# A change to a kernel

A Trainium2 kernel in raw Bass. Each change is traced through the code before it is run; then its result is given, and at the end why.

## The inputs

From the reference program:

~~~python
kernel_name = 'mk_gnn_preln_d4_gnn_r8_eb46f0'
~~~

The reference program's inputs, by name, type and shape:

~~~text
x: float32 [12500, 32]
src: int32 [400000]
dst: int32 [400000]
edge_attr_10: float32 [400000, 10]
edge_attr_3: float32 [400000, 3]
edge_attr_32: float32 [400000, 32]
edge_attr_4: float32 [400000, 4]
edge_attr_8: float32 [400000, 8]
edge_weight: float32 [400000]
L0_gnn_eps: float32 [1]
L1_gnn_W1: float32 [10, 16]
L1_gnn_W2: float32 [16, 896]
L3_gnn_fc_w1: float32 [8, 256]
L3_gnn_fc_w2: float32 [256, 256]
~~~

## The kernel

This version passes the check below. Parts that the changes do not touch are left out, as marked.

~~~python
from contextlib import ExitStack
import concourse.bass as bass
from concourse import mybir
F32 = mybir.dt.float32
BF16 = mybir.dt.bfloat16
I32 = mybir.dt.int32
ALU = mybir.AluOpType
ACT = mybir.ActivationFunctionType
AX = mybir.AxisListType
N, D, E = 12500, 32, 400000
P = 128
T = 5
GE = P * T
G = E // GE
NP, NJ = 125, N // 125
EJ = E // NP
UNROLL = 4
PEEL = G - (G - 2 * UNROLL + 3) // UNROLL * UNROLL
TRASH = P
WIN = 32
# ... lines 21 to 33 left out
EMB_ROWS = (EMB1 + EMB3) * T
SPLIT = 3
SUM1, MSG1 = 64, 96
EPS = 1e-5
TANH_GAIN = 1.593
class Group:
    def __init__(self, base, i=None):
        self.base, self.i = base, i
    def slot(self, n):
        return self.base % n
    def times(self, per, more=0):
        at = per * self.base + more
        return at if self.i is None else self.i * (per * UNROLL) + at
    def turn(self, n):
        at = self.base // n
        return at if self.i is None else self.i * (UNROLL // n) + at
def wait_count(eng, sem, count):
    if isinstance(count, int) and count <= 0:
        return
    eng.wait_ge(sem, count)
# ... lines 54 to 65 left out
class Sems:
    def __init__(self, nc, prefix):
        self.nc, self.prefix, self.made = nc, prefix, {}
# ... lines 69 to 78 left out
        sb = lambda name, shape, dt=F32: ctx.enter_context(nc.sbuf_tensor(name, shape, dt))
        zeros = sb("zeros", [P, 2 * D])
        vec = sb("vec", [NP, EJ * 3])
# ... lines 82 to 160 left out
        sb = lambda name, shape, dt=F32: ctx.enter_context(nc.sbuf_tensor(f"L{layer}_{name}", shape, dt))
# ... lines 162 to 246 left out
def edge_pass(nc, a, layer):
# ... lines 248 to 251 left out
    width = {"e32": 32, "unit": 3, "weight": 1, "e4": 4}
    emb = {1: EMB1, 3: EMB3}.get(layer)
# ... lines 254 to 257 left out
    with ExitStack() as ctx:
        sem = a["sems"][layer]
        sb = lambda name, shape, dt=F32: ctx.enter_context(nc.sbuf_tensor(f"g{layer}_{name}", shape, dt))
        ps = lambda name, shape, dt=F32: ctx.enter_context(nc.psum_tensor(f"g{layer}_{name}", shape, dt))
        idx = {n: [sb(f"i_{n}{s}", [P, T], I32) for s in range(UNROLL)] for n in ("src", "dst")}
# ... lines 263 to 266 left out
        msg = [sb(f"msg{s}", [P, T, D]) for s in range(2)] if layer != 2 else got["dst"]
# ... lines 268 to 270 left out
        earlier = sb("earlier", [P, T, P])
        idxf = sb("idxf", [P, T])
        repeat = sb("repeat", [P, T])
        before = sb("before", [P, P])
# ... lines 275 to 277 left out
        gathered = [sem(f"gathered{s}") for s in range(2)]
        scattered = [sem(f"scattered{s}") for s in range(2)]
        v, load_used, got_used, same_ready, slot_ready, msg_ready, sum_ready, summed_ready, const, const2, weights_in, weights_ready = (
# ... lines 281 to 293 left out
        if layer == 1:
            w1 = sb("w1", [EMB1, HID1])
            w2_in = sb("w2_in", [HID1, 7, MUL1, OUT1])
            w2 = sb("w2", [HID1, 1024])
            vec_w = sb("vec_w", [HID1, MUL1, OUT1])
            vec_w_ready = sem("vec_w_ready")
            ht = [sb(f"ht{s}", [HID1, GE]) for s in range(2)]
# ... lines 301 to 310 left out
            p_h = ps("p_h", [HID1, 1024])
            p_w = [ps(f"p_w{s}", [P, 1024]) for s in range(2)]
        if layer == 3:
            w1 = sb("w1", [EMB3, HID3])
            w2_in = sb("w2_in", [P, 2, 4, MUL3, MUL3])
            w2 = sb("w2", [P, 2, 256])
            ht = [sb(f"ht{s}", [P, 2, GE]) for s in range(2)]
# ... lines 318 to 320 left out
            prods = sb("prods", [P, T, 128])
# ... lines 322 to 326 left out
            p_h = [ps(f"p_h{k}", [P, 1024]) for k in range(2)]
            p_w = ps("p_w", [P, 3 * 512])
        if emb:
            h_mm, ht_ready, w_mm, w_used, red_ready, gate_ready = (
                sem(n) for n in ("h_mm", "ht_ready", "w_mm", "w_used", "red_ready", "gate_ready"))
# ... lines 332 to 358 left out
        def _(pool):
# ... lines 360 to 367 left out
            def gather(g):
# ... lines 369 to 373 left out
                for n in gathers:
                    for t in range(T):
# ... lines 376 to 378 left out
                        ).then_inc(gathered[s2], 16)
# ... lines 380 to 399 left out
            for s in range(2):
                pool.wait_ge(scattered[s], SCATTERED * ((G + 1 - s) // 2))
        @block.vector
        def _(dve):
# ... lines 404 to 430 left out
            def body(g):
# ... lines 432 to 457 left out
                dve.wait_ge(gathered[s2], g.turn(2) * GATHERED + GATHERED)
                if layer == 0:
                    link(vec.tensor_add(got["src"][s2][:], got["src"][s2][:], attr["e32"][s][:]))
                    vec.tensor_scalar_max(msg[s2][:], got["src"][s2][:], 0.0).then_inc(msg_ready, 1)
                    dve.wait_ge(msg_ready, g.times(1, 1))
# ... lines 463 to 466 left out
                if layer == 1:
# ... lines 468 to 474 left out
                    for t in range(T):
                        b = (g.base * T + t) % 2
                        dve.wait_ge(w_mm, g.times(T, t + 1))
                        vec.tensor_mul(prod[:, t, :].rearrange("p (o u) -> p o u", u=32), p_w[b][:, 0:768].rearrange("p (o u) -> p o u", u=32),
                                       spread(u32[:, t, :], [P, 24, 32], 1))
                        vec.tensor_tensor(prodv[:, t, :].rearrange("p (k w u) -> p k w u", w=8, u=16),
                                          spread(p_w[b][:, 768:896].rearrange("p (w u) -> p w u", u=16), [P, 3, 8, 16], 1),
                                          spread(v16[:, t, :, :].rearrange("p u k -> p k u"), [P, 3, 8, 16], 2), ALU.mult
                                          ).then_inc(w_used, 1)
                    dve.wait_ge(w_used, g.times(T, T))
                    vec.tensor_reduce(red[:], prod[:].rearrange("p t (o u) -> p t o u", u=32), AX.X, ALU.add).then_inc(red_ready, 1)
# ... lines 486 to 495 left out
                    vec.tensor_scalar_mul(msg[s2][:, :, 8:32], vout[:].rearrange("p t w k -> p t (w k)"), 0.25).then_inc(msg_ready, 1)
                    dve.wait_ge(msg_ready, g.times(1, 1))
                    vec.sem_inc(got_used)
                    vec.sem_inc(load_used)
                if layer == 3:
# ... lines 501 to 506 left out
                    dve.wait_ge(w_mm, g.times(1, 1))
                    pw = p_w[:, 0:1280].rearrange("p (t c) -> p t c", c=256)
# ... lines 509 to 516 left out
                    ins.then_inc(w_used, 1)
                    dve.wait_ge(w_used, g.times(1, 1))
# ... lines 519 to 524 left out
                    vec.tensor_add(msg[s2][:, :, 8:32].rearrange("p t (w k) -> p t w k", k=3), vout[:],
                                   rv[:].rearrange("p (t k) w -> p t w k", k=3)).then_inc(msg_ready, 1)
                    dve.wait_ge(msg_ready, g.times(1, 1))
# ... lines 528 to 535 left out
        def _(pe):
            def sum_repeats(g):
                s2 = g.slot(2)
                pe.wait_ge(same_ready, g.times(1, 1))
                if layer == 2:
                    pe.wait_ge(gathered[s2], g.turn(2) * GATHERED + GATHERED)
                else:
                    pe.wait_ge(msg_ready, g.times(1, 1))
# ... lines 544 to 551 left out
            def body(g):
                s, s2 = g.slot(UNROLL), g.slot(2)
                if layer == 1:
                    pe.wait_ge(loaded[s], g.turn(UNROLL) * LOADS + LOADS)
                    wait_count(pe, ht_ready, g.times(1))
# ... lines 557 to 559 left out
                    last.then_inc(h_mm, 1)
                    pe.wait_ge(ht_ready, g.times(1, 1))
                    for t in range(T):
# ... lines 563 to 565 left out
                        wait_count(pe, w_used, g.times(T, t - 1))
# ... lines 567 to 569 left out
                        last.then_inc(w_mm, 1)
                elif layer == 3:
                    pe.wait_ge(loaded[s], g.turn(UNROLL) * LOADS + LOADS)
                    wait_count(pe, ht_ready, g.times(1))
# ... lines 574 to 577 left out
                    last.then_inc(h_mm, 1)
                    if g.base >= 1:
                        sum_repeats(Group(g.base - 1, g.i))
                    pe.wait_ge(ht_ready, g.times(1, 1))
                    wait_count(pe, w_used, g.times(1))
# ... lines 583 to 586 left out
                    last.then_inc(w_mm, 1)
                else:
                    sum_repeats(g)
            if emb:
# ... lines 591 to 595 left out
            if emb:
                sum_repeats(Group(G - 1))
# ... lines 598 to 601 left out
        def _(act):
# ... lines 603 to 608 left out
            def body(g):
                s2 = g.slot(2)
                if layer == 1:
                    act.wait_ge(h_mm, g.times(1, 1))
                    wait_count(act, w_mm, g.times(T, -T))
                    nc.scalar.activation(ht[s2][:], p_h[:, 0:GE], ACT.Relu,
                                         scale=0.2 ** 0.5 / 4.0).then_inc(ht_ready, 1)
# ... lines 616 to 618 left out
                    wait_count(act, msg_ready, g.times(1, -1))
                    nc.scalar.activation(gate[s2][:], red[:, :, 0:16], ACT.Tanh, scale=1.0 / 32 ** 0.5).then_inc(gate_ready, 1)
                elif layer == 3:
                    act.wait_ge(h_mm, g.times(1, 1))
                    wait_count(act, w_mm, g.times(1, -1))
                    for k in range(2):
                        last = nc.scalar.activation(ht[s2][:, k, :], p_h[k][:, 0:GE], ACT.Relu,
                                                    scale=0.5 / 16.0 * (1.0 / 128.0) ** 0.5 / (E / N) ** 0.5)
                    last.then_inc(ht_ready, 1)
                    if g.base >= 1:
                        copy_sums(Group(g.base - 1, g.i))
                else:
                    copy_sums(g)
# ... lines 632 to 639 stand in the diff
    for step in range(WARM):
        body(plain(step))
    with eng.Fori(0, (G - WARM) // UNROLL) as i:
        for c in range(UNROLL):
            body(lambda k, c=c: Group(WARM + c - k, i))
    for step in range(G, G + DEPTH):
        body(plain(step))
assert (G - WARM) % UNROLL == 0 and WARM > DEPTH + UNROLL
def done(eng, sem, g):
    eng.wait_ge(sem, g.times(1, 1))
def free(eng, sem, g, slots):
    wait_count(eng, sem, g.times(1, 1 - slots))
# ... lines 652 to 656 left out
def window_setup(nc, a):
    with ExitStack() as ctx:
        sem = Sems(nc, "win")
        sb = lambda name, shape, dt=F32: ctx.enter_context(nc.sbuf_tensor(f"win_{name}", shape, dt))
        GP = G // NP
        dst = sb("dst", [NP, GP, GE], I32)
        row = sb("row", [NP, GP, GE], I32)
# ... lines 664 to 666 left out
        negrel = sb("negrel", [NP, GP, GE])
        rel_row = sb("rel_row", [NP, GP, GE], BF16)
        spans = sb("spans", [1, G])
# ... lines 670 to 690 left out
        def _(dve):
# ... lines 692 to 694 left out
            vec.tensor_reduce(low[:], dst[:], AX.X, ALU.min).then_inc(v, 1)
            vec.tensor_reduce(high[:], dst[:], AX.X, ALU.max).then_inc(v, 1)
# ... lines 697 to 699 left out
            vec.tensor_tensor(negrel[:], spread(low[:], [NP, GP, GE], 2), dst[:], ALU.subtract).then_inc(v, 1)
            vec.tensor_tensor(rel_row[:], row[:], spread(low[:], [NP, GP, GE], 2), ALU.subtract).then_inc(v, 1)
            dve.wait_ge(back, 32)
            vec.tensor_reduce(a["widest"][:], spans[:], AX.X, ALU.max).then_inc(widest_ready, 1)
    sem.clear()
def pair_setup(nc, a):
    CHUNKS, BLOCKS = 10, PAIRS // NP // 10
    PIECES = ((0, 2), (2, 4), (4, BLOCKS))
    GATHERED = 16 * BLOCKS
    with ExitStack() as ctx:
        sem = Sems(nc, "pair")
        sb, ps = tensors(nc, ctx, "pair")
# ... lines 712 to 788 left out
        def _(dve):
# ... lines 790 to 802 left out
            def search(c):
                dve.wait_ge(heads_in[c % 2], (c // 2 + 1) * GATHERED)
                link(vec.tensor_tensor(under[:], heads[c % 2][:], spread(node[:, blocks(c)], [NP, BLOCKS, HEADS], 2), ALU.is_lt))
                vec.tensor_reduce(place[:, blocks(c)], under[:], AX.X, ALU.add).then_inc(counted, 1)
# ... lines 807 to 811 left out
            def columns(c):
# ... lines 813 to 828 left out
                vec.scalar_tensor_tensor(row_f[s][:], inside[:], -float(OUTSIDE), row_f[s][:], ALU.mult, ALU.add).then_inc(split_ready, 1)
# ... lines 830 to 835 left out
            vec.tensor_reduce(total[:], count[:], AX.X, ALU.add).then_inc(total_ready, 1)
# ... lines 837 to 863 left out
def window_sums(nc, a, layer):
    with ExitStack() as ctx:
        sem = a["sems"][layer]
        PARTS, PJ = 4, NJ // 4
        p_all = ctx.enter_context(nc.psum_tensor(f"f{layer}_sums", [NP, NJ * D], F32)) if layer != 1 else None
# ... lines 869 to 874 left out
        rows = D if layer != 2 else 3 * D
        nodes = a["acc_t"][:, 0:N].rearrange("d (p j) -> d p j", j=NJ)
        @block.tensor
        def _(pe):
# ... lines 879 to 883 left out
            for c in range(PARTS):
                if c >= 2:
                    pe.wait_ge(taken, c - 1)
                for j in range(PJ):
                    bank, at = j // 7, j % 7 * 64
# ... lines 889 to 891 left out
            for c in range(PARTS):
                pe.wait_ge(taken, PARTS - 1 + c if c < 2 else PARTS + c - 1)
                for j in range(PJ):
                    bank, at = j // 16, j % 16 * D
# ... lines 896 to 899 left out
        def _(dve):
            vec = nc.vector
            if layer != 1:
                dve.wait_ge(turned, 1)
                vec.tensor_copy(a["sums_sb"][:], p_all[:]).then_inc(copied, 1)
# ... lines 905 to 908 left out
            for c in range(PARTS):
# ... lines 910 to 918 left out
                vec.tensor_reduce(mixed_sum[c % 2][:], mix[c % 2][:].rearrange("p j k (w u) -> p j k w u", u=8), AX.X, ALU.add).then_inc(mixed, 1)
                dve.wait_ge(mixed, c + 1)
                vec.tensor_copy(sums[:, c * PJ:(c + 1) * PJ, 8:D].rearrange("p j (w k) -> p j k w", k=3), mixed_sum[c % 2][:]).then_inc(copied, 1)
            for c in range(PARTS):
# ... lines 923 to 925 left out
                for bank in range(2):
                    j0, j1 = 16 * bank, min(16 * bank + 16, PJ)
                    own = p_part[:, c % 2, bank, 0:(j1 - j0) * D].rearrange("p (j d) -> p j d", d=D)
# ... lines 929 to 933 left out
def table_sums(nc, a, layer):
    with ExitStack() as ctx:
# ... lines 936 to 940 left out
        def _(sp):
            for t in range(T):
                sp.dma_start(parts[t][:], a["acc"][layer][t][0:N, :].rearrange("(p j) d -> p (j d)", p=NP)).then_inc(sums_in, 16)
# ... lines 944 to 949 left out
def clear_tables(nc, a, layer):
    with ExitStack() as ctx:
# ... lines 952 to 956 left out
        def _(pool):
            pool.memset(zeros[:], 0.0).then_inc(zeroed, 1)
        @block.sync
        def _(sp):
            sp.wait_ge(zeroed, 1)
            for rows in a["acc"][layer]:
                sp.dma_start(rows[0:N, :].rearrange("(p r) d -> p (r d)", p=NP), zeros[0:NP, :]).then_inc(zero_out, 16)
# ... lines 964 to 974 stand in the diff
        dist = self.dist[g.slot(2)]
        free(act, self.hot_ready, g, 2)
        for t in range(T):
# ... lines 978 to 999 stand in the diff
def window_pass_0(nc, a):
    LOADS, GATHERED = 16 * 3, 16 * T
    PIECES = ((0, 2), (2, 4), (4, 5))
# ... lines 1003 to 1009 stand in the diff
        rows = [sb(f"rows{s}", [P, T, D]) for s in range(UNROLL)]
        msg = [sb(f"msg{s}", [P, T, D]) for s in range(2)]
        pair = [sb(f"pair{s}", [P, PAIRS_G, 2]) for s in range(UNROLL)]
        hot_row = [sb(f"hot_row{s}", [P, PAIRS_G, P], BF16) for s in range(2)]
        hot_lo = [sb(f"hot_lo{s}", [P, PAIRS_G, SRC_LO], BF16) for s in range(2)]
        counts = [sb(f"counts{s}", [P, PAIRS_G, SRC_LO], BF16) for s in range(UNROLL)]
        emb = [sb(f"emb{s}", [EMB_ROWS, P]) for s in range(UNROLL)]
# ... lines 1017 to 1021 left out
        p_deg = ps("p_deg", [P, SRC_LO])
        p_count = ps("p_count", [P, 5, 512])
        p_iota = ps("p_iota", [P, P + SRC_LO])
        loaded = [sem(f"loaded{s}") for s in range(UNROLL)]
        idx_in = [sem(f"idx_in{s}") for s in range(UNROLL)]
        gathered = [sem(f"gathered{s}") for s in range(UNROLL)]
# ... lines 1028 to 1031 left out
        iota_ready, pair_hot_ready, count_mm, count_moved, added, msg_ready, zero_ready, deg_ready, deg_moved, deg_turned, deg_copied, deg_out = (
            sem(n) for n in ("iota_ready", "pair_hot_ready", "count_mm", "count_moved", "added", "msg_ready", "zero_ready",
# ... lines 1034 to 1036 left out
        def _(sp):
            def step(at):
                if g := at(0):
                    s, k = g.slot(UNROLL), g.times(1)
                    fetched(sp, gathered, g, GATHERED, UNROLL)
                    sp.nop(nofuse=True)
                    sp.dma_start(idx[s][:], pick(a["src"], k)).then_inc(idx_in[s], 16)
                    free(sp, msg_ready, g, UNROLL)
                    free(sp, w.hot_ready, g, UNROLL)
# ... lines 1046 to 1049 left out
                    sp.dma_start(emb[s][:], pick(a["emb_pack"], k)).then_inc(emb_in[s], 16)
# ... lines 1051 to 1060 left out
            for s in range(UNROLL):
                sp.wait_ge(stored[s], 32 * ((G + UNROLL - 1 - s) // UNROLL))
                sp.wait_ge(emb_out[s], 32 * ((G + UNROLL - 1 - s) // UNROLL))
# ... lines 1064 to 1076 left out
        def _(dve):
# ... lines 1078 to 1080 left out
            def step(at):
                if g := at(1):
# ... lines 1083 to 1087 left out
                    vec.tensor_copy(emb_parts[s][:, 0, :], emb[s][:]).then_inc(emb_high, 1)
# ... lines 1089 to 1092 left out
                    vec.tensor_sub(emb_rest[:], emb[s][:], emb_parts[s][:, 0, :]).then_inc(emb_left, 1)
# ... lines 1094 to 1098 left out
                    vec.tensor_add(rows[s][:], rows[s][:], edge[s][:]).then_inc(added, 1)
# ... lines 1100 to 1102 left out
                    vec.tensor_scalar_max(msg[s2][:], rows[s][:], 0.0).then_inc(msg_ready, 1)
# ... lines 1104 to 1111 left out
        def _(act):
            def step(at):
# ... lines 1114 to 1122 left out
                if g := at(2):
# ... lines 1124 to 1126 left out
                    for layer, rows in EMB.items():
                        act.dma_start(pick(a["emb_parts"][layer].rearrange("g s e n -> g s (e n)"), k).rearrange("s (r c) -> r s c", c=P),
                                      emb_parts[s][first:first + rows * T, :, :]).then_inc(emb_out[s], 16)
# ... lines 1130 to 1132 left out
        def _(pe):
# ... lines 1134 to 1150 left out
            pe.wait_ge(count_moved, len(PIECES) * G)
# ... lines 1152 to 1155 left out
def gather_tile(pool, table, idx, rows, t, sem):
    pool.indirect_dma_start(out=rows[:, t, :], out_offset=None, in_=table[0:N, :],
                            in_offset=bass.IndirectOffsetOnAxis(ap=idx[:, t:t + 1], axis=0)).then_inc(sem, 16)
def gather_rows(pool, table, idx, rows, sem):
    for t in range(T):
        gather_tile(pool, table, idx, rows, t, sem)
def load_weights_3(nc, w2_in, w2):
    vec = nc.vector
    for k in range(2):
# ... lines 1165 to 1168 left out
        vec.tensor_copy(w2[:, k, 128:192].rearrange("h (o u) -> h o u", u=8), r[2])
        last = vec.tensor_copy(w2[:, k, 192:256].rearrange("h (o u) -> h o u", u=8), r[3])
    return last
class StackedEmbedding:
    BLOCKS = ((0, 3, 0), (3, 2, 1), (5, 1, 2))
    def __init__(self, nc, a, layer, sb, columns, depth=None):
        self.nc, self.a, self.layer, sem = nc, a, layer, a["sems"][layer]
        self.rows, self.columns = EMB[layer], columns
        n = 6 * self.rows
        self.depth = depth or n
        self.emb = [sb(f"emb{s}", [self.depth, GE], BF16) for s in range(UNROLL)]
        self.whole, self.rest = sb("w1_whole", [n, columns]), sb("w1_rest", [n, columns])
        self.parts = sb("w1_parts", [n, SPLIT, columns], BF16)
        self.weights = sb("w1", [self.depth, columns], BF16)
        self.whole_in, self.split, self.placed, self.cleared = sem("w1_whole_in"), sem("w1_split"), sem("w1_placed"), sem("w1_cleared")
    def load(self, sp, g, sem):
        table = self.a["emb_parts"][self.layer]
        for first, parts, _ in self.BLOCKS:
            sp.dma_start(self.emb[g.slot(UNROLL)][first * self.rows:(first + parts) * self.rows, :],
                         table[bass.ds(g.times(1), 1), 0:parts, :, :].rearrange("g s e n -> (g s e) n")).then_inc(sem, 16)
    def load_weights(self, sp, source, shape):
        for block in range(6):
            to = self.whole[block * self.rows:(block + 1) * self.rows, :]
            sp.dma_start(to if shape is None else to.rearrange("k (u h) -> k u h", u=shape[1]), source).then_inc(self.whole_in, 16)
        sp.wait_ge(self.split, 4)
        sp.wait_ge(self.cleared, 1)
        for first, parts, part in self.BLOCKS:
            at = slice(first * self.rows, (first + parts) * self.rows)
            sp.dma_start(self.weights[at, :], self.parts[at, part, :]).then_inc(self.placed, 16)
    def split_weights(self, dve):
        vec, parts = self.nc.vector, self.parts
        for tile in self.emb:
            vec.memset(tile[:], 0.0)
        vec.memset(self.weights[:], 0.0).then_inc(self.cleared, 1)
        dve.wait_ge(self.whole_in, 6 * 16)
        vec.tensor_copy(parts[:, 0, :], self.whole[:]).then_inc(self.split, 1)
        dve.wait_ge(self.split, 1)
        vec.tensor_sub(self.rest[:], self.whole[:], parts[:, 0, :]).then_inc(self.split, 1)
        dve.wait_ge(self.split, 2)
        vec.tensor_copy(parts[:, 1, :], self.rest[:]).then_inc(self.split, 1)
        dve.wait_ge(self.split, 3)
        vec.tensor_sub(parts[:, 2, :], self.rest[:], parts[:, 1, :]).then_inc(self.split, 1)
    def ready(self, pe):
        pe.wait_ge(self.placed, 3 * 16)
def window_pass_3(nc, a):
    LOADS, GATHERED = 16 * 5, 16 * T
    BANKS = ((0, 2), (2, 4), (4, T))
# ... lines 1216 to 1231 stand in the diff
        prods = sb("prods", [P, T, 128])
# ... lines 1233 to 1240 stand in the diff
        dots_ready, x_ready, w_used, red_ready, vout_ready, msg_ready, h_mm, ht_ready, w_mm, weights_in, weights_ready = (
            sem(n) for n in ("dots_ready", "x_ready", "w_used", "red_ready", "vout_ready", "msg_ready", "h_mm", "ht_ready",
                             "w_mm", "weights_in", "weights_ready"))
        block = ctx.enter_context(nc.Block())
        @block.sync
        def _(sp):
            sp.dma_start(w2_in[:], a["w2_3"]).then_inc(weights_in, 16)
            hidden.load_weights(sp, a["w1_3"], None)
            def step(at):
                if g := at(0):
                    s, k = g.slot(UNROLL), g.times(1)
                    fetched(sp, gathered, g, GATHERED, UNROLL)
                    sp.nop(nofuse=True)
# ... lines 1254 to 1260 stand in the diff
            pipeline(sp, step)
        @block.gpsimd
        def _(pool):
            def step(at):
                if g := at(0):
                    s = g.slot(UNROLL)
                    free(pool, msg_ready, g, UNROLL)
# ... lines 1268 to 1274 stand in the diff
            vec = nc.vector
            hidden.split_weights(dve)
            dve.wait_ge(weights_in, 16)
# ... lines 1278 to 1284 stand in the diff
                    free(dve, msg_ready, g, 1)
                    v8 = gs[:, :, 8:32].rearrange("p t (u k) -> p t u k", k=3)
                    vec.tensor_mul(dots[:], v8, spread(sh[:, :, 1:4], [P, T, 8, 3], 2)).then_inc(dots_ready, 1)
                    vec.tensor_mul(x16[:, :, 0:8], gs[:, :, 0:8], sh[:, :, 0:1].to_broadcast([P, T, 8]))
                    vec.tensor_mul(sv[:].rearrange("p t k u -> p t u k"), v8, sh[:, :, 0:1].unsqueeze(3).to_broadcast([P, T, 8, 3]))
                    done(dve, dots_ready, g)
# ... lines 1291 to 1297 stand in the diff
                        vec.tensor_mul(prodt[:, t0:t1, :].rearrange("p t (w u) -> p t w u", u=8),
                                       pw[:, :, 128:192].rearrange("p t (w u) -> p t w u", u=8), spread(gs[:, t0:t1, 0:8], [P, n, 8, 8], 2))
                        for t in range(t0, t1):
                            last = vec.tensor_mul(prodv[:, 3 * t:3 * t + 3, :].rearrange("p k (w u) -> p k w u", u=9)[:, :, :, 0:8],
                                                  spread(pw[:, t - t0, 192:256].rearrange("p (w u) -> p w u", u=8), [P, 3, 8, 8], 1),
# ... lines 1303 to 1332 stand in the diff
            pipeline(act, step)
        @block.tensor
        def _(pe):
            pe.wait_ge(weights_ready, 1)
            hidden.ready(pe)
            def step(at):
# ... lines 1339 to 1360 stand in the diff
        self.nc, self.a, self.layer, sem = nc, a, layer, a["sems"][layer]
        self.rel_row = [sb(f"rel_row{s}", [SPLIT * WIN, GE], BF16) for s in range(UNROLL)]
        self.nodes = [sb(f"nodes{s}", [SPLIT * WIN, D], BF16) for s in range(UNROLL)]
        self.hot = [sb(f"hot_t{s}", [SPLIT * WIN, GE], BF16) for s in range(2)]
        self.p_rows = ps("p_rows", [P, T, D])[:] if p_rows is None else p_rows
        self.hot_ready, self.rows_ready = sem("hot_t_ready"), sem("rows_ready")
    def load(self, sp, g, sem):
        s, k = g.slot(UNROLL), g.times(1)
        sp.nop(nofuse=True)
        base = sp.value_load(self.a["base_sb"][0:1, bass.ds(k, 1)], min_val=0, max_val=N - 1)
        sp.dma_start(self.rel_row[s][:], self.a["rel_row"][bass.ds(k, 1), :].to_broadcast([SPLIT * WIN, GE])).then_inc(sem, 16)
        for part in range(SPLIT):
            sp.dma_start(self.nodes[s][part * WIN:(part + 1) * WIN, :],
                         self.a["split"][self.layer][bass.ds(base, WIN), part * D:(part + 1) * D]).then_inc(sem, 16)
    def one_hot(self, dve, g):
        free(dve, self.rows_ready, g, 2)
        self.nc.vector.tensor_scalar(self.hot[g.slot(2)][:], self.rel_row[g.slot(UNROLL)][:], self.a["node_iota"][:, 0:1], None,
                                     ALU.is_equal).then_inc(self.hot_ready, 1)
    def product(self, pe, g):
        done(pe, self.hot_ready, g)
        nodes = self.nodes[g.slot(UNROLL)]
        for t in range(T):
            last = self.nc.tensor.matmul(self.p_rows[:, t, :], self.hot[g.slot(2)][:, t * P:(t + 1) * P], nodes[:],
                                         start=True, stop=True)
        last.then_inc(self.rows_ready, 1)
def window_pass_1(nc, a):
    LOADS_A, LOADS_B, GATHERED = 16 * 7, 16 * 3, 16 * T
    SGT, G_ROWS, T_AT, QUAD, WIDE = 24, 16, 16, 32, 64
    with ExitStack() as ctx:
        sem = a["sems"][1]
# ... lines 1391 to 1397 stand in the diff
        p_src = p_wv[:].rearrange("p (t s w u) -> p s t w u", s=2, w=8, u=8)[:, 0]
        p_dst = p_wv[:].rearrange("p (t s c) -> p s t c", s=2, c=64)[:, 1]
        p_sgt = ps("p_sgt", [P, 4 * P])
        p_he = ps("p_he", [P, 1024])
        p_xt = p_he[0:SPLIT * 32, :]
        p_xe = [ps(f"p_xe{s}", [P, 512]) for s in range(2)]
        idx = [sb(f"idx{s}", [P, T], I32) for s in range(UNROLL)]
        hidden = StackedEmbedding(nc, a, 1, sb, P, P)
# ... lines 1406 to 1408 left out
        rows = [sb(f"rows{s}", [P, T, D]) for s in range(UNROLL)]
# ... lines 1410 to 1414 left out
        xt = [sb(f"xt{s}", [P, GE], BF16) for s in range(2)]
        he = [sb(f"he{s}", [P, GE]) for s in range(UNROLL)]
# ... lines 1417 to 1420 left out
        sgt = [sb(f"sgt{s}", [P, GE]) for s in range(2)]
# ... lines 1422 to 1424 left out
        msg = [sb(f"msg{s}", [P, T, MSG1]) for s in range(2)]
# ... lines 1426 to 1437 left out
        gathered = [sem(f"gathered{s}") for s in range(UNROLL)]
        (he_mm, he_ready, src_copied, dst_copied, dots_ready, q_ready, high_ready, rest_ready, mid_ready, low_ready,
         xt_mm, xt_ready, xe_ready, prod_ready, sgt_tile, wv_ready, wv_used, redv_ready, vout_ready, sgt_first, sgt_last, out_ready,
         gate_ready, gate_copied, msg_ready, weights_in, vec_w_ready, vec_w2_ready, weights_ready, picks, bent_ready, cleared, wdst_ready) = (
# ... lines 1442 to 1448 left out
        def _(sp):
# ... lines 1450 to 1453 left out
            def step(at):
                if g := at(0):
# ... lines 1456 to 1458 left out
                    sp.dma_start(idx[s][:], pick(a["src"], k)).then_inc(idx_in[s], 16)
# ... lines 1460 to 1497 left out
                        gather_tile(pool, a["table"][1], idx[s], rows[s], t, gathered[s])
            pipeline(pool, step)
        @block.vector
        def _(dve):
# ... lines 1502 to 1544 left out
            def step(at):
# ... lines 1546 to 1550 left out
                if g := at(2):
                    done(dve, dots_ready, g)
                    free(dve, low_ready, g, 2)
                    vec.tensor_reduce(x32[g.slot(2)][:, :, 16:32], dots[g.slot(2)][:], AX.X, ALU.add).then_inc(q_ready, 1)
# ... lines 1555 to 1573 left out
                if g := at(4):
# ... lines 1575 to 1577 left out
                    vec.tensor_reduce(redv[:], prodv[:].rearrange("p t (o u) -> p t o u", u=9), AX.X, ALU.add).then_inc(redv_ready, 1)
# ... lines 1579 to 1592 left out
                if g := at(4):
                    s2 = g.slot(2)
                    done(dve, wdst_ready, g)
                    vec.tensor_mul(msg[s2][:, :, 0:SUM1].rearrange("p t (w u) -> p t w u", u=8), wdst[s2][:].rearrange("p t (w u) -> p t w u", u=8),
                                   spread(gate[s2][:, :, 8:16], [P, T, 8, 8], 3)).then_inc(msg_ready, 1)
# ... lines 1598 to 1604 left out
        def _(act):
            def activate(g, t0, t1):
                act.wait_ge(sgt_tile, g.times(T, t1))
                at, n = t0 % 4 * P, (t1 - t0) * P
                nc.scalar.copy(sgt[g.slot(2)][:, t0 * P:t1 * P], p_sgt[:, at:at + n]).then_inc(sgt_last if t1 == T else sgt_first, 1)
            def step(at):
# ... lines 1611 to 1617 left out
                if g := at(1):
# ... lines 1619 to 1623 left out
                    nc.scalar.copy(v16[s][:, :, 0:8, :].rearrange("p t u k -> p t (u k)"), rows[s][:, :, 8:32]).then_inc(src_copied, 1)
                if g := at(4):
# ... lines 1626 to 1628 left out
                    nc.scalar.activation(bent[s2][:], p_out[:, :, 0:G_ROWS], ACT.Tanh, scale=1.0 / 32 ** 0.5).then_inc(bent_ready, 1)
                    done(act, gate_ready, g)
                    free(act, w.acc_ready, g, 2)
                    nc.scalar.copy(msg[s2][:, :, SUM1:SUM1 + 8], gate[s2][:, :, 0:8]).then_inc(gate_copied, 1)
# ... lines 1633 to 1636 left out
                if g := at(1):
# ... lines 1638 to 1644 left out
                    nc.scalar.activation(he[s][:], p_he[:, 0:GE], ACT.Relu, scale=0.2 ** 0.5 / 4.0).then_inc(he_ready, 1)
# ... lines 1646 to 1652 left out
                if g := at(2):
                    done(act, xt_mm, g)
                    wait_count(act, xe_ready, g.times(T, -T))
                    nc.scalar.copy(xt[g.slot(2)][0:SPLIT * 32, :], p_xt[:, 0:GE]).then_inc(xt_ready, 1)
# ... lines 1657 to 1745 left out
def dense_pass_2(nc, a):
    QUARTERS, SLOTS, BANKS = 4, 8, 8
    HI_Q = SRC_HI // QUARTERS
    WIDTH = HI_Q * SRC_LO
    BANK = WIDTH // BANKS
    CHUNKS = (N + P - 1) // P
    with ExitStack() as ctx:
        sem = a["sems"][2]
        sb, ps = tensors(nc, ctx, "d2")
        nodes = sb("nodes", [P, CHUNKS, 3 * D], BF16)
        rows = [sb(f"rows{s}", [P, WIDTH], BF16) for s in range(SLOTS)]
# ... lines 1757 to 1837 left out
        for layer in range(4):
# ... lines 1839 to 1884 left out
~~~

## The check

Each version is built for the chip and then run in the instruction-level simulator with its race detector on. The run must end, and the outputs must be finite and agree with the reference within bounds. A version can fail by a data race, a semaphore race, a deadlock, NaN or inf, wrong values, a read of memory that it has not written, or a refusal by the build. The simulator fills memory that was never written with NaN and refuses most reads of bytes that still belong to an earlier tile.

## Change 1, to the kernel above

~~~diff
--- before.py
+++ after.py
@@ -632,8 +632,8 @@
             groups(act, body)
             if emb:
                 copy_sums(Group(G - 1))
-DEPTH = 4
-WARM = (G - DEPTH - UNROLL) % UNROLL + DEPTH + UNROLL
+DEPTH = 5
+WARM = (G - DEPTH - UNROLL - 1) % UNROLL + DEPTH + UNROLL + 1
 def pipeline(eng, body):
     def plain(step):
         return lambda k: Group(step - k) if 0 <= step - k < G else None
@@ -964,11 +964,12 @@
                 sp.dma_start(rows[N:N + TRASH, :], zeros[0:TRASH, 0:D]).then_inc(zero_out, 16)
             sp.wait_ge(zero_out, 32 * T)
 class WindowPass:
-    def __init__(self, nc, a, layer, sb, ps, p_acc=None, width=D):
+    def __init__(self, nc, a, layer, sb, p_accs, width=D, hots=2):
         self.nc, self.a, self.width, sem = nc, a, width, a["sems"][layer]
+        self.hots, self.accs = hots, len(p_accs)
         self.dist = [sb(f"dist{s}", [P, T, WIN]) for s in range(2)]
-        self.hot = [sb(f"hot{s}", [P, T, WIN]) for s in range(2)]
-        self.p_acc = ps("p_acc", [D, WIN])[:] if p_acc is None else p_acc
+        self.hot = [sb(f"hot{s}", [P, T, WIN]) for s in range(hots)]
+        self.p_accs = p_accs
         self.dist_ready, self.hot_ready, self.acc_ready, self.acc_added = (
             sem(n) for n in ("dist_ready", "hot_ready", "acc_ready", "acc_added"))
     def one_hot(self, act, g, negrel):
@@ -978,22 +979,23 @@
             last = self.nc.scalar.activation(dist[:, t, :], self.a["row_iota"][:, 0:WIN], ACT.Abs, bias=negrel[:, t:t + 1])
         last.then_inc(self.dist_ready, 1)
         done(act, self.dist_ready, g)
-        free(act, self.acc_ready, g, 2)
-        self.nc.scalar.activation(self.hot[g.slot(2)][:], dist[:], ACT.Relu, scale=-1.0, bias=1.0).then_inc(self.hot_ready, 1)
+        free(act, self.acc_ready, g, self.hots)
+        self.nc.scalar.activation(self.hot[g.slot(self.hots)][:], dist[:], ACT.Relu, scale=-1.0, bias=1.0).then_inc(self.hot_ready, 1)
     def sum_window(self, pe, g, msg, msg_ready):
         done(pe, self.hot_ready, g)
         done(pe, msg_ready, g)
-        free(pe, self.acc_added, g, 1)
+        free(pe, self.acc_added, g, self.accs)
         pe.nop(nofuse=True)
         for t in range(T):
-            last = self.nc.tensor.matmul(self.p_acc, msg[:, t, :], self.hot[g.slot(2)][:, t, :], start=t == 0, stop=t == T - 1)
+            last = self.nc.tensor.matmul(self.p_accs[g.slot(self.accs)], msg[:, t, :], self.hot[g.slot(self.hots)][:, t, :],
+                                         start=t == 0, stop=t == T - 1)
         last.then_inc(self.acc_ready, 1)
     def add_window(self, dve, g):
         base = dve.value_load(self.a["base_sb"][0:1, bass.ds(g.times(1), 1)], min_val=0, max_val=N - 1)
         done(dve, self.acc_ready, g)
         free(dve, self.acc_added, g, 1)
         nodes = self.a["acc_t"][0:self.width, bass.ds(base, WIN)]
-        self.nc.vector.tensor_add(nodes, nodes, self.p_acc).then_inc(self.acc_added, 1)
+        self.nc.vector.tensor_add(nodes, nodes, self.p_accs[g.slot(self.accs)]).then_inc(self.acc_added, 1)
 def tensors(nc, ctx, prefix):
     return (lambda name, shape, dt=F32: ctx.enter_context(nc.sbuf_tensor(f"{prefix}_{name}", shape, dt)),
             lambda name, shape, dt=F32: ctx.enter_context(nc.psum_tensor(f"{prefix}_{name}", shape, dt)))
@@ -1003,7 +1005,7 @@
     with ExitStack() as ctx:
         sem = a["sems"][0]
         sb, ps = tensors(nc, ctx, "w0")
-        w = WindowPass(nc, a, 0, sb, ps)
+        w = WindowPass(nc, a, 0, sb, [ps("p_acc", [D, WIN])[:]])
         idx = [sb(f"idx{s}", [P, T], I32) for s in range(UNROLL)]
         edge = [sb(f"edge{s}", [P, T, D]) for s in range(UNROLL)]
         negrel = [sb(f"negrel{s}", [P, T]) for s in range(UNROLL)]
@@ -1216,16 +1218,19 @@
     with ExitStack() as ctx:
         sem = a["sems"][3]
         sb, ps = tensors(nc, ctx, "w3")
-        w = WindowPass(nc, a, 3, sb, ps)
+        p_all = ps("p_all", [P, 8 * 512])
+        p_h = [p_all[:, 2 * P * t0:2 * P * t1].rearrange("p (k e) -> p k e", k=2) for t0, t1 in BANKS]
+        p_w = [p_all[:, (6 + T * s) * 256:(6 + T * s + T) * 256] for s in range(2)]
+        w = WindowPass(nc, a, 3, sb, [p_all[0:D, T * 256 + WIN * s:T * 256 + WIN * (s + 1)] for s in range(2)], hots=UNROLL)
         idx = [sb(f"idx{s}", [P, T], I32) for s in range(UNROLL)]
         harm = [sb(f"harm{s}", [P, T, 4]) for s in range(UNROLL)]
         hidden = StackedEmbedding(nc, a, 3, sb, HID3)
         negrel = [sb(f"negrel{s}", [P, T]) for s in range(UNROLL)]
         rows = [sb(f"rows{s}", [P, T, D]) for s in range(UNROLL)]
-        msg = [sb(f"msg{s}", [P, T, D]) for s in range(2)]
+        msg = [sb(f"msg{s}", [P, T, D]) for s in range(UNROLL)]
         w2_in = sb("w2_in", [P, 2, 4, MUL3, MUL3])
         w2 = sb("w2", [P, 2, 256])
-        ht = [sb(f"ht{s}", [P, 2, GE]) for s in range(2)]
+        ht = [sb(f"ht{s}", [P, 2, GE]) for s in range(UNROLL)]
         x16 = sb("x16", [P, T, 16])
         sv = sb("sv", [P, T, 3, MUL3])
         dots = sb("dots", [P, T, MUL3, 3])
@@ -1233,8 +1238,6 @@
         prodt = sb("prodt", [P, T, 64])
         prodv = sb("prodv", [P, T * 3, 8 * 9])
         rt = sb("rt", [P, T, 8])
-        p_h = [ps(f"p_h{k}", [P, 1024]) for k in range(2)]
-        p_w = ps("p_w", [P, 3 * 512])
         loaded = [sem(f"loaded{s}") for s in range(UNROLL)]
         idx_in = [sem(f"idx_in{s}") for s in range(UNROLL)]
         gathered = [sem(f"gathered{s}") for s in range(UNROLL)]
@@ -1254,7 +1257,7 @@
                     sp.dma_start(idx[s][:], pick(a["src"], k)).then_inc(idx_in[s], 16)
                     free(sp, msg_ready, g, UNROLL)
                     free(sp, w.hot_ready, g, UNROLL)
-                    free(sp, h_mm, g, UNROLL)
+                    wait_count(sp, h_mm, g.times(len(BANKS), len(BANKS) * (1 - UNROLL)))
                     sp.dma_start(harm[s][:].rearrange("p t d -> p (t d)"), pick(a["e4"], k)).then_inc(loaded[s], 16)
                     hidden.load(sp, g, loaded[s])
                     sp.dma_start(negrel[s][:], pick(a["negrel"], k)).then_inc(loaded[s], 16)
@@ -1268,7 +1271,16 @@
                     pool.nop(nofuse=True)
                     arrived(pool, idx_in, g, 16)
                     pool.nop(nofuse=True)
-                    gather_rows(pool, a["table"][3], idx[s], rows[s], gathered[s])
+                    wait_count(pool, msg_ready, g.times(1, -2))
+                    pool.nop(nofuse=True)
+                    gather_tile(pool, a["table"][3], idx[s], rows[s], 0, gathered[s])
+                    wait_count(pool, x_ready, g.times(1, -1))
+                    pool.nop(nofuse=True)
+                    gather_tile(pool, a["table"][3], idx[s], rows[s], 1, gathered[s])
+                    for b in range(len(BANKS)):
+                        wait_count(pool, w_used, g.times(len(BANKS), b + 1 - 2 * len(BANKS)))
+                        pool.nop(nofuse=True)
+                        gather_tile(pool, a["table"][3], idx[s], rows[s], 2 + b, gathered[s])
             pipeline(pool, step)
         @block.vector
         def _(dve):
@@ -1278,7 +1290,7 @@
             load_weights_3(nc, w2_in, w2).then_inc(weights_ready, 1)
             def step(at):
                 if g := at(2):
-                    s2 = g.slot(2)
+                    sm = g.slot(UNROLL)
                     gs, sh = rows[g.slot(UNROLL)], harm[g.slot(UNROLL)]
                     arrived(dve, loaded, g, LOADS)
                     arrived(dve, gathered, g, GATHERED)
@@ -1291,7 +1303,7 @@
                     vec.tensor_reduce(x16[:, :, 8:16], dots[:], AX.X, ALU.add).then_inc(x_ready, 1)
                     done(dve, x_ready, g)
                     for b, (t0, t1) in enumerate(BANKS):
-                        n, pw = t1 - t0, p_w[:, t0 * 256:t1 * 256].rearrange("p (t c) -> p t c", c=256)
+                        n, pw = t1 - t0, p_w[g.slot(2)][:, t0 * 256:t1 * 256].rearrange("p (t c) -> p t c", c=256)
                         dve.wait_ge(w_mm, g.times(len(BANKS), b + 1))
                         vec.tensor_mul(prods[:, t0:t1, :].rearrange("p t (w u) -> p t w u", u=16),
                                        pw[:, :, 0:128].rearrange("p t (w u) -> p t w u", u=16), spread(x16[:, t0:t1, :], [P, n, 8, 16], 2))
@@ -1303,30 +1315,28 @@
                                                   spread(sv[:, t, :, :], [P, 3, 8, 8], 2))
                         last.then_inc(w_used, 1)
                     dve.wait_ge(w_used, g.times(len(BANKS), len(BANKS)))
-                    free(dve, w.acc_ready, g, 2)
+                    free(dve, w.acc_ready, g, UNROLL)
                     vec.tensor_reduce(rt[:], prodt[:].rearrange("p t (w u) -> p t w u", u=8), AX.X, ALU.add).then_inc(red_ready, 1)
-                    vec.tensor_reduce(msg[s2][:, :, 0:8], prods[:].rearrange("p t (w u) -> p t w u", u=16), AX.X, ALU.add)
+                    vec.tensor_reduce(msg[sm][:, :, 0:8], prods[:].rearrange("p t (w u) -> p t w u", u=16), AX.X, ALU.add)
                     done(dve, red_ready, g)
                     vec.tensor_mul(prodv[:].rearrange("p (t k) (w u) -> p t w k u", k=3, u=9)[:, :, :, :, 8], spread(rt[:], [P, T, 8, 3], 3),
                                    spread(sh[:, :, 1:4], [P, T, 8, 3], 2)).then_inc(vout_ready, 1)
-                if g := at(3):
+                if g := at(5):
                     w.add_window(dve, g)
                 if g := at(2):
                     done(dve, vout_ready, g)
-                    vec.tensor_reduce(msg[g.slot(2)][:, :, 8:32].rearrange("p t (w k) -> p t k w", k=3),
+                    vec.tensor_reduce(msg[g.slot(UNROLL)][:, :, 8:32].rearrange("p t (w k) -> p t k w", k=3),
                                       prodv[:].rearrange("p (t k) (w u) -> p t k w u", k=3, u=9), AX.X, ALU.add).then_inc(msg_ready, 1)
             pipeline(dve, step)
         @block.scalar
         def _(act):
             def step(at):
                 if g := at(1):
-                    s2 = g.slot(2)
-                    done(act, h_mm, g)
-                    wait_count(act, w_mm, g.times(len(BANKS), -len(BANKS)))
-                    for k in range(2):
-                        last = nc.scalar.activation(ht[s2][:, k, :], p_h[k][:, 0:GE], ACT.Relu,
-                                                    scale=0.5 / 16.0 * (1.0 / 128.0) ** 0.5 / (E / N) ** 0.5)
-                    last.then_inc(ht_ready, 1)
+                    wait_count(act, w_mm, g.times(len(BANKS), len(BANKS) * (1 - UNROLL)))
+                    for b, (t0, t1) in enumerate(BANKS):
+                        act.wait_ge(h_mm, g.times(len(BANKS), b + 1))
+                        nc.scalar.activation(ht[g.slot(UNROLL)][:, :, t0 * P:t1 * P], p_h[b], ACT.Relu,
+                                             scale=0.5 / 16.0 * (1.0 / 128.0) ** 0.5 / (E / N) ** 0.5).then_inc(ht_ready, 1)
                 if g := at(2):
                     arrived(act, loaded, g, LOADS)
                     w.one_hot(act, g, negrel[g.slot(UNROLL)])
@@ -1339,22 +1349,23 @@
                 if g := at(1):
                     s = g.slot(UNROLL)
                     arrived(pe, loaded, g, LOADS)
-                    free(pe, ht_ready, g, 1)
-                    for k in range(2):
-                        for c0, c1 in ((0, 512), (512, GE)):
-                            last = nc.tensor.matmul(p_h[k][:, c0:c1], hidden.weights[:, k * P:(k + 1) * P], hidden.emb[s][:, c0:c1], start=True, stop=True)
-                    last.then_inc(h_mm, 1)
+                    for b, (t0, t1) in enumerate(BANKS):
+                        wait_count(pe, ht_ready, g.times(len(BANKS), b + 1 - len(BANKS)))
+                        for k in range(2):
+                            last = nc.tensor.matmul(p_h[b][:, k, :], hidden.weights[:, k * P:(k + 1) * P], hidden.emb[s][:, t0 * P:t1 * P],
+                                                    start=True, stop=True)
+                        last.then_inc(h_mm, 1)
                 if g := at(2):
-                    done(pe, ht_ready, g)
                     for bank, (t0, t1) in enumerate(BANKS):
-                        wait_count(pe, w_used, g.times(len(BANKS), bank + 1 - len(BANKS)))
+                        pe.wait_ge(ht_ready, g.times(len(BANKS), bank + 1))
+                        wait_count(pe, w_used, g.times(len(BANKS), bank + 1 - 2 * len(BANKS)))
                         for t in range(t0, t1):
                             for k in range(2):
-                                last = nc.tensor.matmul(p_w[:, t * 256:(t + 1) * 256], ht[g.slot(2)][:, k, t * P:(t + 1) * P], w2[:, k, :],
+                                last = nc.tensor.matmul(p_w[g.slot(2)][:, t * 256:(t + 1) * 256], ht[g.slot(UNROLL)][:, k, t * P:(t + 1) * P], w2[:, k, :],
                                                         start=k == 0, stop=k == 1)
                         last.then_inc(w_mm, 1)
-                if g := at(3):
-                    w.sum_window(pe, g, msg[g.slot(2)], msg_ready)
+                if g := at(4):
+                    w.sum_window(pe, g, msg[g.slot(UNROLL)], msg_ready)
             pipeline(pe, step)
 class WindowGather:
     def __init__(self, nc, a, layer, sb, ps, p_rows=None):
@@ -1391,7 +1402,7 @@
         sb, ps = tensors(nc, ctx, "w1")
         p_low = ps("p_low", [P, 512])
         p_rows = p_low[:, 0:T * D].rearrange("p (t d) -> p t d", d=D)
-        w = WindowPass(nc, a, 1, sb, ps, p_low[0:MSG1, T * D:T * D + WIN], MSG1)
+        w = WindowPass(nc, a, 1, sb, [p_low[0:MSG1, T * D:T * D + WIN]], MSG1)
         p_out = p_low[:, T * D + WIN:T * (D + WIDE) + WIN].rearrange("p (t o) -> p t o", o=WIDE)
         wg = WindowGather(nc, a, 1, sb, ps, p_rows)
         p_wv = ps("p_wv", [P, T * P])
~~~

### Trace

1. Hunks in order.
 - `DEPTH` goes from 4 to 5, and `WARM` gets a new formula.
 - `WindowPass` takes `p_accs` and `hots`. `hot`, the accumulators and their `free` calls use those counts.
 - Pass 0 passes a one-element list.
 - Pass 3 gets one PSUM tensor `p_all` [128, 4096] holding `p_h` (3 pieces), `p_w` (2 slots) and 2 accumulators. `msg`, `ht` and `hot` go to 4 slots.
 - The `sp` wait on `h_mm` is scaled to three per group.
 - The `pool` gathers are paced by `msg_ready`, `x_ready` and `w_used`.
 - `dve` uses `p_w[g.slot(2)]` and four `msg` slots, and its add moves to `at(5)`.
 - `act` works per piece, `pe` works per piece, and the window sum moves to `at(4)`.
 - Pass 1 passes its accumulator in a list.

2. Pipeline bounds. G = 400000/640 = 625. The old `WARM` is 617 % 4 + 8 = 9. The new one is 615 % 4 + 10 = 13. The assert needs (625-13) % 4 = 0 and 13 > 9, and both hold. Warm steps are 0..12, the loop runs 153 trips over steps 13..624, and the tail runs 625..629. `at(5)` at step 629 gives group 624, so the last add is issued. `at(4)` at step 629 gives 625, which is not below G, hence None. The smallest base in the loop is 8, so `3*8-9` and similar counts stay positive. Passes 0 and 1 only get an extra step, in which their shallower stages return None.

3. PSUM map in fp32 columns, 512 per bank.
 - `p_h`: 0:512, 512:1024, 1024:1280.
 - Accumulators: 1280:1312 and 1312:1344, in bank 2.
 - `p_w[0]`: 1536:2816. `p_w[1]`: 2816:4096.

 Nothing overlaps. Every `p_w` tile starts at a multiple of 256 and every `p_h[b][:, k, :]` has at most 256 columns, so no matmul output crosses a bank. The old tensors took 4+3 banks plus `p_acc`. `p_h` and `p_w` had to stay bank-aligned for their 512-column outputs, so all eight banks were in use and no outer PSUM tensor can be live. 16 KiB fits.

4. Does `start=True` harm a neighbour in a shared bank? The Trainium skill's PSUM page says such a matmul clears written bits, not data, across the bank and the quadrants written. In `pe`, the k=0/k=1 pair of each `p_w` tile is issued back to back, and the five accumulator matmuls of `sum_window` are also consecutive. The `p_h[2]` matmuls in bank 2 come before or after a whole sum, never inside it. No open group loses its bits.

5. `p_h` handshake. `pe` waits `ht_ready >= 3g+b+1-3`. For g=1, b=0 that is 1, the first activation of group 0. `act` waits `h_mm >= 3g+b+1` and increments `ht_ready` once per piece. The read `p_h[b]` is [128,2,256] or [128,2,128], and `ht[..][:, :, t0*P:t1*P]` has the same shape. The pieces cover columns 0:256, 256:512 and 512:640, all of GE. For g=624, b=2 the `h_mm` count is 1875, the final total.

6. `ht` reuse. `act` waits `w_mm >= 3g-9`. At g=4 this is 3, so group 0 has been multiplied before slot 0 is rewritten. `pe` waits for each `ht_ready` piece before the tiles reading it. Closed.

7. `p_w` reuse. `pe` waits `w_used >= 3g+bank+1-6`. At g=2, bank 0 this is 1, which is piece 0 of group 0, the same slot. `dve` waits `w_mm >= 3g+b+1`, and the increment sits on the last `prodv` multiply, after the other reads of the piece on that strict FIFO engine. For g=3, bank 2 the wait is 6, group 1 finished. The bytes are ordered.

8. Is the bank ordered too? `p_w[1]` starts at 2816, halfway through bank 5. Its piece (0,2) spans banks 5 and 6, and piece (2,4) spans banks 6 and 7. While `dve` reads tile 1 in bank 6, `pe` may write tile 2 in bank 6, with only the group g-2 wait. Bank 5 holds tile 4 of `p_w[0]` and tile 0 of `p_w[1]`. Bank 2 has `act` reading `p_h[2]` while `pe` may write an accumulator. The PSUM page calls such overlap a collision on silicon, even at disjoint columns, so this is a real exposure on the chip. Whether the check models it by bank or by bytes is not printed. Pass 1 places `p_rows`, its accumulator and `p_out` in `p_low`, one 512-column tensor. There `act` reads `p_out`, `dve` reads the accumulator and `pe` writes, with the accumulator guarded by its own `acc_added`. That suggests byte-level ordering is what is judged, but the other waits of pass 1 are left out. This stays an open risk.

9. Accumulators. `sum_window` waits `acc_added >= g-1`. For g=2 that is 1, so group 0 was added before slot 0 is restarted. `add_window` waits `acc_ready >= g+1` and reads the same `g.slot(2)`. For one accumulator `base % 1` is 0 and the wait is the old one. The accumulation into `acc_t` still waits `acc_added >= g`.

10. `hot` and `msg`. `act` waits `acc_ready >= g-3` before `hot[g%4]`, so group g-4 is summed. `dist` keeps two slots behind `free(act, self.hot_ready, g, 2)`. `dve` has the same `acc_ready` bound before either reduce into `msg[g%4]`. `sum_window` reads slot g%4 after `msg_ready >= g+1`, raised by the second reduce, which is issued after the first on the FIFO engine.

11. Loads. `sp` waits `h_mm >= 3(g-3)`. At g=4 this is 3, so the last reader of `emb[0]` is finished. `harm` is covered by `msg_ready` and `negrel` by `hot_ready`, both at g-4.

12. Gathers. Tiles are 0, 1, then 2+b for b=0..2, so five increments of 16 still meet `GATHERED`. Is there a cycle? The new waits ask for `msg_ready` through group g-3, `x_ready` through g-2, and `w_used` through piece b of g-2. `dve` on g-2 needs no gathers later than those of g-2. `rows[s]` is still guarded by `free(pool, msg_ready, g, UNROLL)`. Each count has one incrementing engine and grows monotonically.

13. Deadlock across engines at step k. `dve` needs `w_mm` for k-2, issued by `pe` in step k before `sum_window(k-4)`. The previous `pe` step held `sum_window(k-5)`, needing `msg_ready` for k-5 (`dve` step k-3) and the add of k-7 (`dve` step k-2). The `dve` add of k-5 needs `pe` step k-1. `act` in step k needs `h_mm` for k-1, issued first in `pe` step k. Its `one_hot` for k-2 needs `acc_ready` for k-6, from `pe` step k-2. In the tail, step 629 adds 624, summed at 628. No cycle.

14. Legality and space. `dve` reads of `p_w[1]` cross a bank. The skill's errata page allows one instruction to read several PSUM banks, and each multiply has only one PSUM tensor. SBUF grows by 10240 (`ht`) + 1280 (`msg`) + 1280 (`hot`) bytes per partition. The pass's own tensors come to roughly 52 KiB, beside `acc_t` at about 50 KB, which looks far from 208 KiB.

15. Weighing. All byte-level hazards close and all counts reach their totals. The riskiest new access is `dve` reading tile 1 of `p_w[1]` while `pe` fills tile 2 in bank 6. Its bytes are closed by `wait_count(pe, w_used, g.times(len(BANKS), bank + 1 - 2 * len(BANKS)))`, its bank by nothing. If bank overlap is judged, a bank conflict comes first. Otherwise the version is expected to pass, which the shared `p_low` bank makes the likelier outcome.

Verdict before the run: it passes the check (chance of passing: 77 in 100).

### Result

The version failed with a data race.

~~~text
PsumBankConflict: PSUM bank conflict (core 0): DVE READ(w3_p_all) and the earlier PE WRITE(w3_p_all) both use PSUM bank 5, partitions 0-31, and nothing orders them: the earlier instruction is PE instruction #61170 and engine DVE is only synchronized with PE instructions through #61162.
Prior Instruction I-20683 :  PE Matmult out=[dt.float32@w3_p_all_set+2816:[[4096, 128], [1, 256]]] in=[dt.float32@w3_w2_set+256:[[512, 128], [1, 256]], dt.float32@w3_ht1_set+640:[[1280, 128], [1, 128]]] start_tensor_calc=False stop_tensor_calc=True tile_size=(128, 128) tile_position=(0, 0) 
Current Instruction I-19432 : DVE TensorTensor wait:S[edge3_w_mm]>=3 out=[dt.float32@w3_prods_set+512:[[640, 128], [1, 128]]] in=[dt.float32@w3_p_all_set+2560:[[4096, 128], [1, 128]], dt.float32@w3_x16_set+64:[[80, 128], [16, 1], [0, 8], [1, 16]]] op=AluOpType.mult 
~~~

## Trying a fix

Step 8 found this: in bank 5, column 2560 is tile 4 of `p_w[0]`, read by DVE after `w_mm>=3`; column 2816 is tile 0 of `p_w[1]`, PE #61170. A repair needs bank-sized pieces with ordered reuse, also separating accumulators from each other and `p_h[2]`.

~~~diff
--- before.py
+++ after.py
@@ -1220,7 +1220,9 @@
         sb, ps = tensors(nc, ctx, "w3")
         p_all = ps("p_all", [P, 8 * 512])
-        p_h = [p_all[:, 2 * P * t0:2 * P * t1].rearrange("p (k e) -> p k e", k=2) for t0, t1 in BANKS]
-        p_w = [p_all[:, (6 + T * s) * 256:(6 + T * s + T) * 256] for s in range(2)]
-        w = WindowPass(nc, a, 3, sb, [p_all[0:D, T * 256 + WIN * s:T * 256 + WIN * (s + 1)] for s in range(2)], hots=UNROLL)
+        H_RING, W_RING = 2, 4
+        ring = lambda g, b, slots: (len(BANKS) * g.base + b) % slots * 512
+        p_h = lambda g, b, n: p_all[:, ring(g, b, H_RING):ring(g, b, H_RING) + 2 * P * n].rearrange("p (k e) -> p k e", k=2)
+        p_w = lambda g, b, n: p_all[:, H_RING * 512 + ring(g, b, W_RING):H_RING * 512 + ring(g, b, W_RING) + 256 * n].rearrange("p (t c) -> p t c", c=256)
+        w = WindowPass(nc, a, 3, sb, [p_all[0:D, (6 + s) * 512:(6 + s) * 512 + WIN] for s in range(2)], hots=UNROLL)
         idx = [sb(f"idx{s}", [P, T], I32) for s in range(UNROLL)]
         harm = [sb(f"harm{s}", [P, T, 4]) for s in range(UNROLL)]
@@ -1304,5 +1306,5 @@
                     done(dve, x_ready, g)
                     for b, (t0, t1) in enumerate(BANKS):
-                        n, pw = t1 - t0, p_w[g.slot(2)][:, t0 * 256:t1 * 256].rearrange("p (t c) -> p t c", c=256)
+                        n, pw = t1 - t0, p_w(g, b, t1 - t0)
                         dve.wait_ge(w_mm, g.times(len(BANKS), b + 1))
                         vec.tensor_mul(prods[:, t0:t1, :].rearrange("p t (w u) -> p t w u", u=16),
@@ -1336,5 +1338,5 @@
                     for b, (t0, t1) in enumerate(BANKS):
                         act.wait_ge(h_mm, g.times(len(BANKS), b + 1))
-                        nc.scalar.activation(ht[g.slot(UNROLL)][:, :, t0 * P:t1 * P], p_h[b], ACT.Relu,
+                        nc.scalar.activation(ht[g.slot(UNROLL)][:, :, t0 * P:t1 * P], p_h(g, b, t1 - t0), ACT.Relu,
                                              scale=0.5 / 16.0 * (1.0 / 128.0) ** 0.5 / (E / N) ** 0.5).then_inc(ht_ready, 1)
                 if g := at(2):
@@ -1351,7 +1353,7 @@
                     arrived(pe, loaded, g, LOADS)
                     for b, (t0, t1) in enumerate(BANKS):
-                        wait_count(pe, ht_ready, g.times(len(BANKS), b + 1 - len(BANKS)))
+                        wait_count(pe, ht_ready, g.times(len(BANKS), b + 1 - H_RING))
                         for k in range(2):
-                            last = nc.tensor.matmul(p_h[b][:, k, :], hidden.weights[:, k * P:(k + 1) * P], hidden.emb[s][:, t0 * P:t1 * P],
+                            last = nc.tensor.matmul(p_h(g, b, t1 - t0)[:, k, :], hidden.weights[:, k * P:(k + 1) * P], hidden.emb[s][:, t0 * P:t1 * P],
                                                     start=True, stop=True)
                         last.then_inc(h_mm, 1)
@@ -1359,8 +1361,8 @@
                     for bank, (t0, t1) in enumerate(BANKS):
                         pe.wait_ge(ht_ready, g.times(len(BANKS), bank + 1))
-                        wait_count(pe, w_used, g.times(len(BANKS), bank + 1 - 2 * len(BANKS)))
+                        wait_count(pe, w_used, g.times(len(BANKS), bank + 1 - W_RING))
                         for t in range(t0, t1):
                             for k in range(2):
-                                last = nc.tensor.matmul(p_w[g.slot(2)][:, t * 256:(t + 1) * 256], ht[g.slot(UNROLL)][:, k, t * P:(t + 1) * P], w2[:, k, :],
+                                last = nc.tensor.matmul(p_w(g, bank, t1 - t0)[:, t - t0, :], ht[g.slot(UNROLL)][:, k, t * P:(t + 1) * P], w2[:, k, :],
                                                         start=k == 0, stop=k == 1)
                         last.then_inc(w_mm, 1)
~~~

Banks 0-1 ring the hidden pieces, 2-5 ring the weight pieces, and 6 and 7 hold one accumulator each. Every bank's next PE write waits for its last reader. A loop trip advances 12 pieces, divisible by 2 and 4, so slots stay static. The tighter waits reach only work already issued, so no cycle appears. Unprinted lines and another fault hidden behind this one remain the main risks; passing is likely. Chance of passing: 85 in 100.

The patched version passed the check.

The run confirms that the bank conflict is gone and the new counts complete; the patched version was not run on a chip. The patch cures the fault with one bank per piece and per accumulator. It gives up run-ahead: weight pieces go from six in flight to four, and the third hidden piece now waits for its own group's first activation. No run tested the accumulator or `p_h` hunks alone.

## Why change 1 failed

The deciding rule, in the message and the Trainium skill's PSUM page, is that two engines need an order per bank × quadrant, not per byte. PE's wait on `w_used` for group 1, piece 0 asks for 3+1-6 = -2, which `wait_count` skips, while DVE's reads of group 0's tile 4 are finished only at a `w_used` count of 3.

Before change 1 each piece had one bank of `p_w` [P, 3 * 512] to itself, guarded by `bank + 1 - len(BANKS)`.

The page measured such overlap at disjoint columns: `PSUM_COLLISION` and mostly wrong reads. A chip would be harmed whenever the accesses overlap in time.

The trace in hindsight. Step 8 found the exact pair and the missing wait, then discounted them: "That suggests byte-level ordering is what is judged". Pass 1's `p_low` does not support that, because sharing a bank proves nothing unless its accesses are shown to be unordered. The check's list says only "a data race", without naming bytes or banks, and the PSUM page pointed to banks.

Step 15 named bank 6 as the riskiest. Its overlap is unordered too, but the message reports bank 5, with group 0 against group 1. Step 3's "512-column outputs" holds for the old `p_h` only: each matmul output in the old `p_w` had 256 columns. The verdict does not turn on this.

Step 9 closed on bytes only. Both accumulators lie in bank 2, partitions 0 to 31, and `free(pe, self.acc_added, g, self.accs)` lets PE write one while DVE reads the other. That is another conflict, likely but not reported. Step 8's overlap of `p_h[2]` with an accumulator is one more, also not reported. The patched version has neither: the accumulators lie in banks 6 and 7, one each, and the `p_h` pieces in banks 0 and 1.

To carry over. When PSUM buffers are packed into one tensor or given more slots, divide every piece's column range, counted in fp32 elements, by 512. For any two engines that meet in one bank and quadrant, look for a wait that orders them, even where the columns are disjoint.
